# A change to a kernel

A Trainium2 kernel in Tile for eight cores. Each change is traced through the code before it is run; then its result is given, and at the end why.

## The kernel

This version passes the check below.

~~~python
from concourse import mybir
from concourse.libnrt import (
    PhysicalAddress,
    get_dma_mask_from_physical,
    logical_to_physical_core_id,
)
F32 = mybir.dt.float32
BF16 = mybir.dt.bfloat16
ACT = mybir.ActivationFunctionType
ALU = mybir.AluOpType
P = 128
NB = 8
NT = 4
NP = 8
D = 1024
HALF = D // 2
L = NT - 1
def input_shard_spec():
    return {
        "x": (("core_a", "core_b", "hbm"), None, None),
        "L0_ffn_W": (("core_a", "core_b", "hbm"), None),
        "cond_128": (("core_a", "core_b", "hbm"), None),
    }
def kernel(tc, ins, outs):
    nc = tc.nc
    x, cond = ins["x"], ins["cond_128"]
    bias, cw, ccw = ins["fside_S_0"], ins["L0_cond_weight"], ins["L0_cond_c_weight"]
    W, bf, A, Bm, ps = (ins["L0_ffn_" + k] for k in ("W", "b", "A", "B", "p_scores"))
    x, cond, bias, cw, ccw, W, bf, A, Bm, ps = (
        h[tuple(slice(None) for _ in h.shape)] for h in (x, cond, bias, cw, ccw, W, bf, A, Bm, ps)
    )
    out_rows = outs[0][:, :, :].rearrange("n c l -> (n c) l").rearrange("(r t p) j -> t p r j", r=8, t=NT)
    with (
        tc.tile_pool(name="const", bufs=1) as cp,
        tc.tile_pool(name="work", bufs=2) as wp,
        tc.psum_pool(name="psb", bufs=1) as pb,
        tc.psum_pool(name="pss", bufs=2) as psm,
        tc.manual_schedule(),
    ):
        recv = [cp.tile([P, 2, 7, HALF], BF16, name=f"recv{t}") for t in range(NT)]
        K = [[pb.tile([P, 512], F32, name=f"K{i}{j}", tag=f"K{i}{j}") for j in range(2)] for i in range(3)]
        w_nat = cp.tile([64, 16, 9], BF16, name="w_nat")
        nc.sync.dma_start(out=w_nat[:], in_=cw)
        w_mine = cp.tile([P, D], BF16, name="w_mine")
        nc.scalar.dma_start(out=w_mine[:], in_=W)
        wt_mine = cp.tile([P, NP, P], BF16, name="wt_mine")
        wT = cp.tile([P, 2, 8, 4, P], BF16, name="wT")
        warm = cp.tile([P, 512], BF16, name="warm")
        nc.vector.memset(warm[:], 0.0)
        act_warm = cp.tile([1, 8], F32, name="act_warm")
        nc.vector.memset(act_warm[:], 1.0)
        nc.scalar.activation(act_warm[:], act_warm[:], ACT.Sqrt)
        ident = cp.tile([P, P], BF16, name="ident")
        cond_sb = cp.tile([NB, 128], BF16, name="cond_sb")
        nc.gpsimd.dma_start(out=cond_sb[:], in_=cond)
        ccw_sb = cp.tile([64, 128], BF16, name="ccw_sb")
        nc.gpsimd.dma_start(out=ccw_sb[:], in_=ccw)
        nc.gpsimd.memset(ident[:], 0.0)
        nc.gpsimd.affine_select(
            out=ident[:], in_=ident[:], compare_op=ALU.not_equal, fill=1.0,
            base=0, pattern=[[-1, P]], channel_multiplier=1,
        )
        mask = cp.tile([64, 2, 4], BF16, name="mask")
        nc.gpsimd.memset(mask[:], 1.0)
        nc.gpsimd.affine_select(
            out=mask[:], in_=mask[:], compare_op=ALU.is_ge, fill=0.0,
            base=0, pattern=[[0, 2], [-16, 4]], channel_multiplier=1,
        )
        nc.gpsimd.affine_select(
            out=mask[:], in_=mask[:], compare_op=ALU.is_ge, fill=0.0,
            base=15, pattern=[[0, 2], [16, 4]], channel_multiplier=-1,
        )
        ps_sb = cp.tile([P, 1], BF16, name="ps_sb")
        nc.gpsimd.dma_start(out=ps_sb[:], in_=ps.unsqueeze(1).to_broadcast([8, 16]).unsqueeze(2))
        pair = cp.tile([P, 2, 2, 64], F32, name="pair")
        x_pad = [cp.tile([P, D + 8], BF16, name=f"x{t}") for t in range(NT)]
        ones = cp.tile([P, P], BF16, name="ones")
        nc.gpsimd.memset(ones[:], 1.0)
        minus = cp.tile([P, P], BF16, name="minus")
        nc.gpsimd.memset(minus[:], -1.0)
        odd = cp.tile([P, 1], F32, name="odd")
        for t in range(NT):
            nc.gpsimd.memset(x_pad[t][:, 0:4], 0.0)
            nc.gpsimd.memset(x_pad[t][:, D + 4 : D + 8], 0.0)
        E = cp.tile([64, 9, 8, 16], BF16, name="E")
        for eng, k0 in ((nc.vector, 0), (nc.vector, 3), (nc.vector, 6)):
            eng.tensor_tensor(
                out=E[:, k0 : k0 + 3],
                in0=w_nat[:, :, k0 : k0 + 3].rearrange("o c k -> o k c").unsqueeze(2).to_broadcast([64, 3, 8, 16]),
                in1=mask[:].rearrange("o a g -> o (a g)").unsqueeze(1).unsqueeze(3).to_broadcast([64, 3, 8, 16]),
                op=ALU.mult,
            )
        nc.vector.tensor_reduce(out=odd[:], in_=ident[:, 1::2], axis=mybir.AxisListType.X, op=ALU.add)
        with tc.collective(
            replica_groups=[list(range(8))], shared_outs=[wT[:]] + [r[:] for r in recv], sems=8 * NT + 4
        ) as cc:
            def load_x(t, eng=nc.sync):
                eng.dma_start(
                    out=x_pad[t][:, 4 : D + 4],
                    in_=x[2 * t : 2 * t + 2].rearrange("n c l -> (n c) l"),
                )
            load_x(0)
            load_x(1)
            bias_sb = cp.tile([1, 64], BF16, name="bias_sb")
            nc.sync.dma_start(out=bias_sb[:], in_=bias.unsqueeze(0))
            bf_row = cp.tile([1, D], BF16, name="bf_row")
            nc.sync.dma_start(out=bf_row[:], in_=bf.unsqueeze(0))
            a_nat = cp.tile([P, 8, NP * 16], BF16, name="a_nat")
            nc.sync.dma_start(out=a_nat[:], in_=A.rearrange("e (b p) r -> b e (p r)", p=NP))
            b_sb = cp.tile([P, D], BF16, name="b_sb")
            nc.sync.dma_start(out=b_sb[:], in_=Bm.rearrange("e r o -> (e r) o"))
            x_h = cp.tile([P, 2, HALF], BF16, name="x_h")
            bf_h = cp.tile([P, HALF], BF16, name="bf_h")
            def load_late():
                load_x(2, nc.gpsimd)
                load_x(3, nc.gpsimd)
                for h in range(2):
                    nc.gpsimd.dma_start(
                        out=x_h[:, h], in_=x[2 * L + h].rearrange("c (a l) -> a c l", a=2)
                    )
                nc.gpsimd.dma_start(
                    out=bf_h[:],
                    in_=bf.rearrange("(a l) -> a l", a=2).unsqueeze(1).to_broadcast([2, 64, HALF]),
                )
            def dummy(n, cols=512):
                for _ in range(n):
                    nc.tensor.matmul(
                        K[0][0][:, 0:cols], lhsT=warm[:, 0:P], rhs=warm[:, 0:cols], start=True, stop=True
                    )
            dummy(5)
            def share_w():
                w_ps = psm.tile([P, NP, P], BF16, name="w_ps", tag="sm")
                for p in range(NP):
                    nc.tensor.transpose(w_ps[:, p], w_mine[:, p::8], ident[:])
                nc.scalar.copy(out=wt_mine[:, 0:4], in_=w_ps[:, 0:4])
                nc.vector.tensor_copy(out=wt_mine[:, 4:8], in_=w_ps[:, 4:8])
                for k in range(2):
                    inc = cc.remote_dma_broadcast_einops(
                        wT[:, k].rearrange("b r p j -> b r (p j)"),
                        wt_mine[:, 4 * k : 4 * k + 4].rearrange("b p j -> b (p j)"),
                        remote_sem=cc.sems[8 * NT + 2 + k], repeat="R p f -> S p R f",
                    )
                    cc.wait_inc(cc.sems[8 * NT + 2 + k], inc, acquire=[wT[:, k]])
                load_late()
            def w_cols(p, c0, cn):
                return wT[:, p // 4, c0 // P : (c0 + cn) // P, p % 4, :]
            share_w()
            sent = [[] for _ in range(8)]
            cT = cp.tile([P, 72], BF16, name="cT")
            hi = cp.tile([P, 8, 64], BF16, name="hi")
            nctx = [cp.tile([P, 2, 64], BF16, name="nctx0"), cp.tile([P, 6, 64], BF16, name="nctx1")]
            def small():
                return psm.tile([P, 512], F32, name="zc", tag="sm")
            def ctx_t():
                c_ps = psm.tile([P, 72], BF16, name="c_ps", tag="sm")
                nc.tensor.transpose(c_ps[:, 0:8], cond_sb[:], ident[0:8, 0:8])
                nc.tensor.transpose(c_ps[:, 8:72], ccw_sb[:], ident[0:64, 0:64])
                nc.scalar.copy(out=cT[:], in_=c_ps[:])
            def ctx_m(n0, n1, bank):
                ctx_ps = bank[:].rearrange("p (n o) -> p n o", o=64)
                for n in range(n0, n1):
                    nc.tensor.matmul(
                        ctx_ps[:, n], lhsT=cT[:, n : n + 1].to_broadcast([P, P]), rhs=cT[:, 8:72],
                        start=n == n0, stop=False, skip_group_check=True,
                    )
                nc.tensor.matmul(
                    ctx_ps[:, n0:n1], lhsT=ones[0:1, :],
                    rhs=bias_sb[:].unsqueeze(1).to_broadcast([1, n1 - n0, 64]),
                    start=False, stop=True, skip_group_check=True,
                )
                nc.scalar.copy(out=hi[:, n0:n1], in_=ctx_ps[:, n0:n1])
                nc.vector.scalar_tensor_tensor(
                    out=nctx[n0 // 2][:], in0=hi[:, n0:n1], scalar=odd[:], in1=ctx_ps[:, n0:n1],
                    op0=ALU.mult, op1=ALU.subtract,
                )
            ctx_t()
            v_ps = psm.tile([P, 9, 64], BF16, name="v_ps", tag="sm")
            V = cp.tile([P, 9, 64], BF16, name="V")
            for r in range(9):
                nc.tensor.transpose(
                    v_ps[:, 8 - r, :], E[:, r].rearrange("o n c -> o (n c)"), ident[0:64, 0:64]
                )
            nc.scalar.copy(out=V[:], in_=v_ps[:])
            ps_f = cp.tile([P, 1], F32, name="ps_f")
            yT = [cp.tile([P, NP, P], BF16, name=f"yT{t}") for t in range(NT)]
            order = [7] + [i for i in range(16) if i not in (7, 8)] + [8]
            def conv_mm(t, cps):
                for i, s in enumerate(order):
                    p0, p1 = max(0, s - 8), min(7, s)
                    r0, npz = 8 - s + p0, p1 - p0 + 1
                    for q in range(4):
                        n2, h = q // 2, q % 2
                        rows = slice(32 * q, 32 * q + 32)
                        nc.tensor.matmul(
                            cps[n2][h][:, p0 * 32 : (p1 + 1) * 32],
                            lhsT=x_pad[t][rows, s : s + 8 * 127 + 1 : 8],
                            rhs=V[rows, r0 : r0 + npz, h * 32 : h * 32 + 32],
                            start=i == 0, stop=False, tile_position=(32 * q, 0),
                            skip_group_check=True,
                        )
                for q in range(4):
                    n2, h = q // 2, q % 2
                    rows = slice(32 * q, 32 * q + 2)
                    nc.tensor.matmul(
                        cps[n2][h][:, 0:256], lhsT=minus[rows, :],
                        rhs=nctx[min(t, 1)][rows, 2 * max(t - 1, 0) + n2, h * 32 : h * 32 + 32]
                        .unsqueeze(1).to_broadcast([2, NP, 32]),
                        start=False, stop=True, tile_position=(32 * q, 0), skip_group_check=True,
                    )
            def conv_evac(t, cps, on_act=(0, 1)):
                for q in range(4):
                    n2, h = q // 2, q % 2
                    o = n2 * 64 + h * 32
                    eng = nc.scalar.copy if q in on_act else nc.vector.tensor_copy
                    eng(
                        out=yT[t][:, :, o : o + 32],
                        in_=cps[n2][h][:, 0:256].rearrange("b (p o) -> b p o", p=NP),
                    )
            a_sb = cp.tile([P, NP, 8, 16], BF16, name="a_sb")
            def z_mm(t, bank, off, g, c0, cn):
                for p in range(NP):
                    nc.tensor.matmul(
                        bank[:, off : off + cn], lhsT=yT[t][:, p], rhs=w_cols(p, 256 * g + c0, cn),
                        start=p == 0, stop=p == NP - 1, skip_group_check=True,
                    )
            uT = [None] * NT
            def u_mm(t):
                u_ps = psm.tile([P, P], F32, name="u_ps", tag="sm")
                for p in range(NP):
                    nc.tensor.matmul(
                        u_ps[:], lhsT=a_sb[:, p].rearrange("b e r -> b (e r)"), rhs=yT[t][:, p],
                        start=p == 0, stop=p == NP - 1,
                    )
                uT[t] = wp.tile([P, P], BF16, name="uT")
                if t == 0:
                    nc.scalar.activation(uT[t][:], u_ps[:], ACT.Copy, scale=ps_f[:])
                else:
                    nc.vector.tensor_scalar(
                        out=uT[t][:], in0=u_ps[:], scalar1=ps_f[:], scalar2=None, op0=ALU.mult
                    )
            st = [cp.tile([P, 11], F32, name=f"st{t}") for t in range(NT)]
            def m_mm(t, m_ps):
                for j in range(2):
                    nc.tensor.matmul(
                        m_ps[j][:], lhsT=uT[t][:], rhs=b_sb[:, j * 512 : (j + 1) * 512],
                        start=True, stop=True,
                    )
                return m_ps
            m_sb = {}
            def m_evac(t, m_ps, step=None):
                s = st[t]
                if step != 1:
                    m_sb[t] = wp.tile([P, D], F32, name="m_sb")
                    for j in range(2):
                        js = slice(j * 512, (j + 1) * 512)
                        if t == 0 and j == 1:
                            nc.vector.tensor_copy(out=m_sb[t][:, js], in_=m_ps[j][:])
                        else:
                            nc.scalar.copy(out=m_sb[t][:, js], in_=m_ps[j][:])
                if step == 0:
                    return
                junk = wp.tile([P, D], BF16, name="junk")
                if t == 0:
                    for j in range(2):
                        js = slice(j * 512, (j + 1) * 512)
                        nc.scalar.activation(
                            junk[:, js], m_sb[t][:, js], ACT.Square, accum_out=s[:, 10 * j : 10 * j + 1]
                        )
                    nc.scalar.activation(s[:, 1:2], s[:, 0:1], ACT.Sqrt, bias=s[:, 10:11])
                else:
                    nc.scalar.activation(junk[:], m_sb[t][:], ACT.Square, accum_out=s[:, 0:1])
                    nc.scalar.activation(s[:, 1:2], s[:, 0:1], ACT.Sqrt)
                nc.gpsimd.tensor_scalar(
                    out=s[:, 2:3], in0=s[:, 1:2], scalar1=1e-6, scalar2=2.0, op0=ALU.add, op1=ALU.mult,
                )
            zb, zx = {}, {}
            def z_part(t, bank, i, c0, c1, last, between=None):
                if t not in zb:
                    zb[t] = wp.tile([P, D], F32, name="zb")
                    zx[t] = wp.tile([P, D], F32, name="zx")
                cs = slice(c0, c1)
                s = st[t]
                nc.vector.tensor_tensor(
                    out=zb[t][:, cs], in0=bank[:, 0 : c1 - c0], in1=bf_bc[:, cs], op=ALU.add
                )
                junk = wp.tile([P, 512], BF16, name="junkz")
                nc.scalar.activation(
                    junk[:, 0 : c1 - c0], zb[t][:, cs], ACT.Square, accum_out=s[:, 4 + i : 5 + i]
                )
                if last:
                    between()
                    nc.vector.tensor_tensor(out=s[:, 7:8], in0=s[:, 4:5], in1=s[:, 5:6], op=ALU.add)
                eng = nc.vector if last else nc.gpsimd
                eng.tensor_tensor(
                    out=zx[t][:, cs], in0=zb[t][:, cs], in1=x_pad[t][:, 4 + c0 : 4 + c1], op=ALU.add
                )
            o_sb = [cp.tile([P, D], BF16, name=f"o{t}") for t in range(NT)]
            def fin(t, between=lambda: None):
                s = st[t]
                nc.vector.reciprocal(s[:, 3:4], s[:, 2:3])
                nc.scalar.activation(s[:, 8:9], s[:, 6:7], ACT.Sqrt, bias=s[:, 7:8])
                nc.vector.tensor_scalar(
                    out=s[:, 9:10], in0=s[:, 8:9], scalar1=s[:, 3:4], scalar2=1.0,
                    op0=ALU.mult, op1=ALU.min,
                )
                between()
                for j in range(2):
                    js = slice(j * 512, (j + 1) * 512)
                    nc.vector.scalar_tensor_tensor(
                        out=o_sb[t][:, js], in0=m_sb[t][:, js], scalar=s[:, 9:10], in1=zx[t][:, js],
                        op0=ALU.mult, op1=ALU.add,
                    )
                send(
                    tc, cc, sent, t, False, recv[t], [(out_rows[t][:, 0, :], o_sb[t][:])],
                    [
                        (8 * t + 4 * j + q, o_sb[t][32 * q : 32 * q + 32, js], recv[t][32 * q : 32 * q + 32, j],
                         out_rows[t][32 * q : 32 * q + 32, 1:8, js])
                        for j, js in enumerate((slice(0, HALF), slice(HALF, D)))
                        for q in range(4)
                    ],
                )
            def pair_build():
                nc.gpsimd.tensor_copy(
                    out=pair[:, 0], in_=ident[:].rearrange("p (a c) -> p a c", a=2)
                )
                nc.gpsimd.tensor_copy(out=pair[:, 1, 0], in_=ident[:, 64:128])
                nc.gpsimd.tensor_copy(out=pair[:, 1, 1], in_=ident[:, 0:64])
                nc.gpsimd.tensor_tensor(
                    out=pair[:, 0], in0=pair[:, 0], in1=pair[:, 1], op=ALU.add
                )
            def pair_sum(out, col, first, last):
                nc.tensor.matmul(
                    out, lhsT=pair[:, 0].rearrange("p a c -> p (a c)"), rhs=col, start=first, stop=last,
                    skip_group_check=True,
                )
            nc.gpsimd.tensor_copy(out=ps_f[:], in_=ps_sb[:])
            nc.gpsimd.tensor_copy(out=a_sb[:], in_=a_nat[:].rearrange("b e (p r) -> b p e r", p=NP))
            pair_build()
            ctx_m(0, 2, small())
            bf_bc = cp.tile([P, D], BF16, name="bf_bc")
            for j in range(2):
                js = slice(j * HALF, (j + 1) * HALF)
                nc.tensor.matmul(K[0][j][:], lhsT=ones[0:1, :], rhs=bf_row[:, js], start=True, stop=True)
                nc.scalar.copy(out=bf_bc[:, js], in_=K[0][j][:])
            conv_mm(0, (K[1], K[2]))
            conv_evac(0, (K[1], K[2]))
            ctx_m(2, 8, K[0][1])
            conv_mm(1, (K[1], K[2]))
            conv_evac(1, (K[1], K[2]))
            u_mm(0)
            m_mm(0, K[0])
            m_evac(0, K[0])
            zA, zB = K[1]
            z_mm(0, zA, 0, 0, 0, 256)
            z_mm(0, zA, 256, 1, 0, 256)
            z_part(0, zA, 0, 0, 512, False)
            z_mm(0, zB, 0, 2, 0, 256)
            z_part(0, zB, 1, 512, 768, False)
            zC = small()
            z_mm(0, zC, 0, 3, 0, 256)
            z_part(0, zC, 2, 768, 1024, True, lambda: u_mm(1))
            fin(0)
            a, b, c = 2, 0, 1
            for t in range(1, L):
                (zA, zB), cps, m_ps = K[a], (K[b], K[c]), K[c]
                late = t == L - 1
                z_mm(t, zA, 0, 0, 0, 256)
                m_mm(t, m_ps)
                m_evac(t, m_ps)
                z_mm(t, zA, 256, 1, 0, 256)
                z_part(t, zA, 0, 0, 512, False)
                if not late:
                    conv_mm(t + 1, cps)
                z_mm(t, zB, 0, 2, 0, 256)
                if not late:
                    conv_evac(t + 1, cps)
                z_part(t, zB, 1, 512, 768, False)
                zC = small()
                z_mm(t, zC, 0, 3, 0, 256)
                if late:
                    conv_mm(t + 1, cps)
                z_part(t, zC, 2, 768, 1024, True, (lambda: None) if late else (lambda: u_mm(t + 1)))
                if late:
                    fin(t, lambda: conv_evac(t + 1, cps, (0, 2, 3)))
                else:
                    fin(t)
                    a, b, c = c, a, b
            o_h = cp.tile([P, 2, HALF], BF16, name="o_h")
            zbh = cp.tile([P, 2, HALF], F32, name="zbh")
            zxh = cp.tile([P, 2, HALF], F32, name="zxh")
            sq = [cp.tile([P, 2], F32, name=f"sq{h}") for h in range(3)]
            sh = [cp.tile([P, 2], F32, name=f"sh{h}") for h in range(2)]
            sums = [psm.tile([P, 2], F32, name=f"sums{h}", tag="sm") for h in (2, 0, 1)]
            sums = sums[1:] + sums[:1]
            def zh_mm(h, bank, k, ps=range(NP)):
                for p in ps:
                    for a in range(2):
                        nc.tensor.matmul(
                            bank[64 * a : 64 * a + 64, 0:256],
                            lhsT=yT[L][:, p, 64 * h : 64 * h + 64], rhs=w_cols(p, 512 * a + 256 * k, 256),
                            start=p == 0, stop=p == NP - 1, tile_position=(0, 64 * a),
                            skip_group_check=True,
                        )
            def zh_part(h, bank, k):
                ks = slice(256 * k, 256 * k + 256)
                nc.vector.tensor_tensor(
                    out=zbh[:, h, ks], in0=bank[:, 0:256], in1=bf_h[:, ks], op=ALU.add
                )
                if h == 0 and k == 0:
                    return
                js = slice(0, HALF) if h == 0 else ks
                junk = wp.tile([P, HALF], BF16, name="junkh")
                nc.scalar.activation(
                    junk[:, js], zbh[:, h, js], ACT.Square, accum_out=sq[h][:, k : k + 1]
                )
            def zx_part(eng, h, k):
                ks = slice(256 * k, 256 * k + 256)
                eng.tensor_tensor(
                    out=zxh[:, h, ks], in0=zbh[:, h, ks], in1=x_h[:, h, ks], op=ALU.add
                )
            def mh_mm(h, bank):
                for a in range(2):
                    nc.tensor.matmul(
                        bank[64 * a : 64 * a + 64, :], lhsT=uT[L][:, 64 * h : 64 * h + 64],
                        rhs=b_sb[:, a * HALF : (a + 1) * HALF], start=True, stop=True,
                        tile_position=(0, 64 * a), skip_group_check=True,
                    )
                junk = wp.tile([P, HALF], BF16, name="junkz")
                nc.scalar.activation(junk[:], bank[:], ACT.Square, accum_out=sq[2][:, h : h + 1])
            mn = cp.tile([P, 6], F32, name="mn")
            def mh_norm():
                nc.scalar.activation(mn[:, 0:2], sums[2][:], ACT.Sqrt)
                nc.vector.tensor_scalar(
                    out=mn[:, 2:4], in0=mn[:, 0:2], scalar1=1e-6, scalar2=2.0, op0=ALU.add, op1=ALU.mult,
                )
                nc.vector.reciprocal(mn[:, 4:6], mn[:, 2:4])
            def z_norm(h):
                s = sh[h]
                for k in range(1 - h, 2):
                    pair_sum(sums[h][:, 0:1], sq[h][:, k : k + 1], k == 1 - h, k == 1)
                nc.scalar.activation(s[:, 0:1], sums[h][:, 0:1], ACT.Sqrt)
                nc.vector.tensor_scalar(
                    out=s[:, 1:2], in0=s[:, 0:1], scalar1=mn[:, 4 + h : 5 + h], scalar2=1.0,
                    op0=ALU.mult, op1=ALU.min,
                )
            def fin_h(h, m_ps):
                s = sh[h]
                nc.vector.scalar_tensor_tensor(
                    out=o_h[:, h], in0=m_ps[:], scalar=s[:, 1:2], in1=zxh[:, h],
                    op0=ALU.mult, op1=ALU.add,
                )
                rows = out_rows[L][64 * h : 64 * h + 64]
                send(
                    tc, cc, sent, L + h, h == 1, recv[L],
                    [(rows[:, 0].rearrange("c (a l) -> a c l", a=2), o_h[:, h])],
                    [
                        (8 * L + 4 * h + q, o_h[32 * q : 32 * q + 32, h], recv[L][32 * q : 32 * q + 32, h],
                         rows[32 * (q % 2) : 32 * (q % 2) + 32, 1:8, q // 2 * HALF : (q // 2 + 1) * HALF])
                        for q in range(4)
                    ],
                )
            (zA, zB), (m0, m1), (y0, y1) = K[a], K[b], K[c]
            zh_mm(0, zA, 0)
            zh_part(0, zA, 0)
            zx_part(nc.gpsimd, 0, 0)
            u_mm(L)
            zh_mm(0, zB, 1, range(4))
            mh_mm(0, m0)
            mh_mm(1, m1)
            zh_mm(0, zB, 1, range(4, NP))
            zh_part(0, zB, 1)
            zx_part(nc.gpsimd, 0, 1)
            zh_mm(1, y0, 0, range(4))
            pair_sum(sums[2][:], sq[2][:], True, True)
            mh_norm()
            zh_mm(1, y0, 0, range(4, NP))
            z_norm(0)
            zh_part(1, y0, 0)
            zh_mm(1, y1, 1)
            fin_h(0, m0)
            zh_part(1, y1, 1)
            zx_part(nc.vector, 1, 0)
            zx_part(nc.vector, 1, 1)
            z_norm(1)
            fin_h(1, m1)
def send(tc, cc, sent, k, last, recv, own, pieces):
    nc = tc.nc
    for arm in tc.SwitchCoreId([mybir.EngineType.Pool, mybir.EngineType.SP], n=256):
        rank = arm.logical % 8
        base = arm.logical - rank
        node = arm.node_id_4
        root = logical_to_physical_core_id(base, node, trn_type="TRN2")
        if rank == 0:
            inc = 0
            for r in range(1, 8):
                ph = logical_to_physical_core_id(base + r, node, trn_type="TRN2")
                inc += bin(get_dma_mask_from_physical(ph, root)).count("1")
            if k == 0:
                cc.wait_entry_barrier(synchronizes=[recv[:]])
            for dst, src in own:
                nc.sync.dma_start(out=dst, in_=src)
            for sem, _, land, dst in pieces:
                cc.wait_inc(cc.sems[sem], inc, acquire=[land])
                nc.sync.dma_start(out=dst, in_=land)
        else:
            pa = PhysicalAddress.from_phys(root, node_id=node)
            mask = get_dma_mask_from_physical(arm.pa.phys, root)
            done = cc.sems[8 * NT + k % 2]
            for sem, src, land, _ in pieces:
                cc.remote_dma(
                    land[:, rank - 1, :], src, remote_sem=cc.sems[sem], local_sem=done,
                    pid=pa.pnc, routing_id=pa.rid, dma_engine_mask=mask,
                )
            sent[rank].append((done, bin(mask).count("1") * len(pieces), [p[1] for p in pieces]))
            while len(sent[rank]) > (0 if last else 1):
                sem, n, srcs = sent[rank].pop(0)
                cc.wait_inc(sem, n, acquire_for_writing=srcs, block_collective=True)
~~~

## The check

Each version is built for the chip and then run in the instruction-level simulator with its race detector on. The run must end, and the outputs must be finite and agree with the reference within bounds. A version can fail by a data race, a semaphore race, a deadlock, NaN or inf, wrong values, a read of memory that it has not written, or a refusal by the build. The simulator fills memory that was never written with NaN and refuses most reads of bytes that still belong to an earlier tile. Tile gives a tile its slot at its first write; tiles of one tag take their slots in the order in which the code first writes them, while other ready work may be reordered; a deadlock over slots is found when the kernel is built. The race detector takes semaphore waits and drains, with what follows from them, as order. Queue order serves between TensorE's matmuls and transposes, except in the row-tile case below; on another engine it does not order a compute instruction's write after an earlier compute instruction's read, whatever the distance. It also counts as data races, when nothing orders them, two engines on one PSUM bank and 32-partition quadrant, reads included; two matmuls from different row tiles of one tiling mode into one bank and quadrant; and two Pool instructions in which different Q7 cores both read or both write the same 16 partitions, the cores being counted from each operand's start partition. A wait on an engine's compute instruction covers its earlier compute instructions. Most reads of SBUF or PSUM bytes last written under another tensor's name are refused, padding included.

## Change 1, to the kernel above

~~~diff
--- before.py
+++ after.py
@@ -14,11 +14,13 @@
 NP = 8
 D = 1024
 HALF = D // 2
+WA = P + 16
 L = NT - 1
 def input_shard_spec():
     return {
         "x": (("core_a", "core_b", "hbm"), None, None),
         "L0_ffn_W": (("core_a", "core_b", "hbm"), None),
+        "L0_ffn_A": (("core_a", "core_b", "hbm"), None, None),
         "cond_128": (("core_a", "core_b", "hbm"), None),
     }
 def kernel(tc, ins, outs):
@@ -39,22 +41,24 @@
     ):
         recv = [cp.tile([P, 2, 7, HALF], BF16, name=f"recv{t}") for t in range(NT)]
         K = [[pb.tile([P, 512], F32, name=f"K{i}{j}", tag=f"K{i}{j}") for j in range(2)] for i in range(3)]
+        w_mine = cp.tile([P, D], BF16, name="w_mine")
+        nc.sync.dma_start(out=w_mine[:], in_=W)
         w_nat = cp.tile([64, 16, 9], BF16, name="w_nat")
         nc.sync.dma_start(out=w_nat[:], in_=cw)
-        w_mine = cp.tile([P, D], BF16, name="w_mine")
-        nc.scalar.dma_start(out=w_mine[:], in_=W)
-        wt_mine = cp.tile([P, NP, P], BF16, name="wt_mine")
-        wT = cp.tile([P, 2, 8, 4, P], BF16, name="wT")
+        a_nat = cp.tile([P, NP, 16], BF16, name="a_nat")
+        nc.scalar.dma_start(out=a_nat[:], in_=A.rearrange("e (b p) r -> b (e p) r", p=NP))
+        cond_sb = cp.tile([NB, 128], BF16, name="cond_sb")
+        nc.scalar.dma_start(out=cond_sb[:], in_=cond)
+        ccw_sb = cp.tile([64, 128], BF16, name="ccw_sb")
+        nc.scalar.dma_start(out=ccw_sb[:], in_=ccw)
+        mine = cp.tile([P, NP, WA], BF16, name="mine")
+        wT = cp.tile([P, 2, 8, 4, WA], BF16, name="wT")
         warm = cp.tile([P, 512], BF16, name="warm")
         nc.vector.memset(warm[:], 0.0)
         act_warm = cp.tile([1, 8], F32, name="act_warm")
         nc.vector.memset(act_warm[:], 1.0)
         nc.scalar.activation(act_warm[:], act_warm[:], ACT.Sqrt)
         ident = cp.tile([P, P], BF16, name="ident")
-        cond_sb = cp.tile([NB, 128], BF16, name="cond_sb")
-        nc.gpsimd.dma_start(out=cond_sb[:], in_=cond)
-        ccw_sb = cp.tile([64, 128], BF16, name="ccw_sb")
-        nc.gpsimd.dma_start(out=ccw_sb[:], in_=ccw)
         nc.gpsimd.memset(ident[:], 0.0)
         nc.gpsimd.affine_select(
             out=ident[:], in_=ident[:], compare_op=ALU.not_equal, fill=1.0,
@@ -70,30 +74,28 @@
             out=mask[:], in_=mask[:], compare_op=ALU.is_ge, fill=0.0,
             base=15, pattern=[[0, 2], [16, 4]], channel_multiplier=-1,
         )
-        ps_sb = cp.tile([P, 1], BF16, name="ps_sb")
-        nc.gpsimd.dma_start(out=ps_sb[:], in_=ps.unsqueeze(1).to_broadcast([8, 16]).unsqueeze(2))
-        pair = cp.tile([P, 2, 2, 64], F32, name="pair")
-        x_pad = [cp.tile([P, D + 8], BF16, name=f"x{t}") for t in range(NT)]
-        ones = cp.tile([P, P], BF16, name="ones")
-        nc.gpsimd.memset(ones[:], 1.0)
-        minus = cp.tile([P, P], BF16, name="minus")
-        nc.gpsimd.memset(minus[:], -1.0)
-        odd = cp.tile([P, 1], F32, name="odd")
-        for t in range(NT):
-            nc.gpsimd.memset(x_pad[t][:, 0:4], 0.0)
-            nc.gpsimd.memset(x_pad[t][:, D + 4 : D + 8], 0.0)
-        E = cp.tile([64, 9, 8, 16], BF16, name="E")
-        for eng, k0 in ((nc.vector, 0), (nc.vector, 3), (nc.vector, 6)):
-            eng.tensor_tensor(
-                out=E[:, k0 : k0 + 3],
-                in0=w_nat[:, :, k0 : k0 + 3].rearrange("o c k -> o k c").unsqueeze(2).to_broadcast([64, 3, 8, 16]),
-                in1=mask[:].rearrange("o a g -> o (a g)").unsqueeze(1).unsqueeze(3).to_broadcast([64, 3, 8, 16]),
-                op=ALU.mult,
-            )
-        nc.vector.tensor_reduce(out=odd[:], in_=ident[:, 1::2], axis=mybir.AxisListType.X, op=ALU.add)
         with tc.collective(
             replica_groups=[list(range(8))], shared_outs=[wT[:]] + [r[:] for r in recv], sems=8 * NT + 4
         ) as cc:
+            pair = cp.tile([P, 2, 2, 64], F32, name="pair")
+            x_pad = [cp.tile([P, D + 8], BF16, name=f"x{t}") for t in range(NT)]
+            ones = cp.tile([P, P], BF16, name="ones")
+            nc.gpsimd.memset(ones[:], 1.0)
+            minus = cp.tile([P, P], BF16, name="minus")
+            nc.gpsimd.memset(minus[:], -1.0)
+            odd = cp.tile([P, 1], F32, name="odd")
+            for t in range(NT):
+                nc.gpsimd.memset(x_pad[t][:, 0:4], 0.0)
+                nc.gpsimd.memset(x_pad[t][:, D + 4 : D + 8], 0.0)
+            E = cp.tile([64, 9, 8, 16], BF16, name="E")
+            for eng, k0 in ((nc.vector, 0), (nc.vector, 3), (nc.vector, 6)):
+                eng.tensor_tensor(
+                    out=E[:, k0 : k0 + 3],
+                    in0=w_nat[:, :, k0 : k0 + 3].rearrange("o c k -> o k c").unsqueeze(2).to_broadcast([64, 3, 8, 16]),
+                    in1=mask[:].rearrange("o a g -> o (a g)").unsqueeze(1).unsqueeze(3).to_broadcast([64, 3, 8, 16]),
+                    op=ALU.mult,
+                )
+            nc.vector.tensor_reduce(out=odd[:], in_=ident[:, 1::2], axis=mybir.AxisListType.X, op=ALU.add)
             def load_x(t, eng=nc.sync):
                 eng.dma_start(
                     out=x_pad[t][:, 4 : D + 4],
@@ -105,14 +107,14 @@
             nc.sync.dma_start(out=bias_sb[:], in_=bias.unsqueeze(0))
             bf_row = cp.tile([1, D], BF16, name="bf_row")
             nc.sync.dma_start(out=bf_row[:], in_=bf.unsqueeze(0))
-            a_nat = cp.tile([P, 8, NP * 16], BF16, name="a_nat")
-            nc.sync.dma_start(out=a_nat[:], in_=A.rearrange("e (b p) r -> b e (p r)", p=NP))
+            load_x(2)
+            ps_sb = cp.tile([P, 1], BF16, name="ps_sb")
+            nc.sync.dma_start(out=ps_sb[:], in_=ps.unsqueeze(1).to_broadcast([8, 16]).unsqueeze(2))
             b_sb = cp.tile([P, D], BF16, name="b_sb")
-            nc.sync.dma_start(out=b_sb[:], in_=Bm.rearrange("e r o -> (e r) o"))
             x_h = cp.tile([P, 2, HALF], BF16, name="x_h")
             bf_h = cp.tile([P, HALF], BF16, name="bf_h")
             def load_late():
-                load_x(2, nc.gpsimd)
+                nc.gpsimd.dma_start(out=b_sb[:], in_=Bm.rearrange("e r o -> (e r) o"))
                 load_x(3, nc.gpsimd)
                 for h in range(2):
                     nc.gpsimd.dma_start(
@@ -132,18 +134,19 @@
                 w_ps = psm.tile([P, NP, P], BF16, name="w_ps", tag="sm")
                 for p in range(NP):
                     nc.tensor.transpose(w_ps[:, p], w_mine[:, p::8], ident[:])
-                nc.scalar.copy(out=wt_mine[:, 0:4], in_=w_ps[:, 0:4])
-                nc.vector.tensor_copy(out=wt_mine[:, 4:8], in_=w_ps[:, 4:8])
+                nc.scalar.copy(out=mine[:, 0:4, 0:P], in_=w_ps[:, 0:4])
+                nc.vector.tensor_copy(out=mine[:, 4:8, 0:P], in_=w_ps[:, 4:8])
+                nc.vector.tensor_copy(out=mine[:, :, P:WA], in_=a_nat[:])
                 for k in range(2):
                     inc = cc.remote_dma_broadcast_einops(
                         wT[:, k].rearrange("b r p j -> b r (p j)"),
-                        wt_mine[:, 4 * k : 4 * k + 4].rearrange("b p j -> b (p j)"),
+                        mine[:, 4 * k : 4 * k + 4].rearrange("b p j -> b (p j)"),
                         remote_sem=cc.sems[8 * NT + 2 + k], repeat="R p f -> S p R f",
                     )
                     cc.wait_inc(cc.sems[8 * NT + 2 + k], inc, acquire=[wT[:, k]])
                 load_late()
             def w_cols(p, c0, cn):
-                return wT[:, p // 4, c0 // P : (c0 + cn) // P, p % 4, :]
+                return wT[:, p // 4, c0 // P : (c0 + cn) // P, p % 4, 0:P]
             share_w()
             sent = [[] for _ in range(8)]
             cT = cp.tile([P, 72], BF16, name="cT")
@@ -216,11 +219,10 @@
                         out=yT[t][:, :, o : o + 32],
                         in_=cps[n2][h][:, 0:256].rearrange("b (p o) -> b p o", p=NP),
                     )
-            a_sb = cp.tile([P, NP, 8, 16], BF16, name="a_sb")
-            def z_mm(t, bank, off, g, c0, cn):
-                for p in range(NP):
-                    nc.tensor.matmul(
-                        bank[:, off : off + cn], lhsT=yT[t][:, p], rhs=w_cols(p, 256 * g + c0, cn),
+            def z_mm(t, bank, off, c0, cn, ps=range(NP)):
+                for p in ps:
+                    nc.tensor.matmul(
+                        bank[:, off : off + cn], lhsT=yT[t][:, p], rhs=w_cols(p, c0, cn),
                         start=p == 0, stop=p == NP - 1, skip_group_check=True,
                     )
             uT = [None] * NT
@@ -228,7 +230,7 @@
                 u_ps = psm.tile([P, P], F32, name="u_ps", tag="sm")
                 for p in range(NP):
                     nc.tensor.matmul(
-                        u_ps[:], lhsT=a_sb[:, p].rearrange("b e r -> b (e r)"), rhs=yT[t][:, p],
+                        u_ps[:], lhsT=wT[:, p // 4, :, p % 4, P:WA], rhs=yT[t][:, p],
                         start=p == 0, stop=p == NP - 1,
                     )
                 uT[t] = wp.tile([P, P], BF16, name="uT")
@@ -334,7 +336,6 @@
                     skip_group_check=True,
                 )
             nc.gpsimd.tensor_copy(out=ps_f[:], in_=ps_sb[:])
-            nc.gpsimd.tensor_copy(out=a_sb[:], in_=a_nat[:].rearrange("b e (p r) -> b p e r", p=NP))
             pair_build()
             ctx_m(0, 2, small())
             bf_bc = cp.tile([P, D], BF16, name="bf_bc")
@@ -347,36 +348,37 @@
             ctx_m(2, 8, K[0][1])
             conv_mm(1, (K[1], K[2]))
             conv_evac(1, (K[1], K[2]))
+            zA, zB = K[0]
+            zC = small()
+            lo, up = range(4), range(4, NP)
+            z_mm(0, zA, 0, 0, 512, lo)
+            z_mm(0, zB, 0, 512, 256, lo)
+            z_mm(0, zC, 0, 768, 256, lo)
+            conv_mm(2, (K[1], K[2]))
+            conv_evac(2, (K[1], K[2]))
             u_mm(0)
-            m_mm(0, K[0])
-            m_evac(0, K[0])
-            zA, zB = K[1]
-            z_mm(0, zA, 0, 0, 0, 256)
-            z_mm(0, zA, 256, 1, 0, 256)
+            z_mm(0, zA, 0, 0, 512, up)
             z_part(0, zA, 0, 0, 512, False)
-            z_mm(0, zB, 0, 2, 0, 256)
+            m_mm(0, K[1])
+            m_evac(0, K[1])
+            z_mm(0, zB, 0, 512, 256, up)
             z_part(0, zB, 1, 512, 768, False)
-            zC = small()
-            z_mm(0, zC, 0, 3, 0, 256)
+            z_mm(0, zC, 0, 768, 256, up)
             z_part(0, zC, 2, 768, 1024, True, lambda: u_mm(1))
             fin(0)
             a, b, c = 2, 0, 1
             for t in range(1, L):
                 (zA, zB), cps, m_ps = K[a], (K[b], K[c]), K[c]
                 late = t == L - 1
-                z_mm(t, zA, 0, 0, 0, 256)
+                z_mm(t, zA, 0, 0, 256)
                 m_mm(t, m_ps)
                 m_evac(t, m_ps)
-                z_mm(t, zA, 256, 1, 0, 256)
+                z_mm(t, zA, 256, 256, 256)
                 z_part(t, zA, 0, 0, 512, False)
-                if not late:
-                    conv_mm(t + 1, cps)
-                z_mm(t, zB, 0, 2, 0, 256)
-                if not late:
-                    conv_evac(t + 1, cps)
+                z_mm(t, zB, 0, 512, 256)
                 z_part(t, zB, 1, 512, 768, False)
                 zC = small()
-                z_mm(t, zC, 0, 3, 0, 256)
+                z_mm(t, zC, 0, 768, 256)
                 if late:
                     conv_mm(t + 1, cps)
                 z_part(t, zC, 2, 768, 1024, True, (lambda: None) if late else (lambda: u_mm(t + 1)))
~~~

### Trace

1. Hunks, in order.
- `WA = P + 16` and a shard spec for `L0_ffn_A`.
- Head: W and cw on sync; A shard, cond and ccw on scalar; `mine` [P,8,144]; `wT` [P,2,8,4,144].
- `pair`, `x_pad`, `ones`, `minus`, `odd`, `E` and their writers move inside `tc.collective`.
- `load_x(2)` and `ps_sb` go to sync; `b_sb` goes to gpsimd in `load_late`.
- `share_w` also packs A; `w_cols` takes `0:P`.
- `a_sb` goes; `u_mm` reads `wT[..., P:WA]`; `z_mm` takes a `ps` range.
- Tile 0's z is split into `lo`/`up` on K[0] and `sm`; conv 2 runs early on K[1], K[2].

2. Is the A shard the right size? x is indexed up to `x[2*L + h]`, row 7, so it is 8 rows per core; W is a [128, 1024] shard. `a_nat` in the old code had e = 8, so each core now gets [1, 1024, 16]. `"e (b p) r -> b (e p) r"` gives [128, 8, 16], which equals the tile. Merging (e p) has e of size 1, whose stride does not matter to the addresses; whether the view code merges a unit dim of another stride is not printed.

3. Layout. d = 8b + p in A, as in `w_mine[:, p::8]` and in yT (partition b, slot p). The copy `mine[:, :, P:WA]` from `a_nat` puts A[rank, 8b+p, r] at columns 128..143. The broadcast with `"R p f -> S p R f"` places the sender at index R, the same index that gives W row block c0 // P. So `wT[:, p // 4, :, p % 4, P:WA]` runs over (e, r), e outer: the column order that `a_sb[:, p]` gave. For p = 5 it reads half 1, slot 1; for p = 7, half 1, slot 3. uT's partitions stay (e r), matching `b_sb` and `ps_f`.

4. Is the broadcast source complete? For k = 0 it reads `mine[:, 0:4]`, 4·144 = 576 contiguous elements. Columns 0:128 come from the ACT copy, 128:144 from VectorE's second write. For k = 1 both come from VectorE. All three writes are issued before the loop, under the name `mine`, so the tile dependencies cover them. The destination per rank is 576 elements too. `inc` comes from the call and goes straight to `wait_inc`, with `acquire=[wT[:, k]]` covering the A columns. No byte of wT read by u_mm is left unwritten.

5. Legality of the new stationary operand: [128, 8, 16], steps 576 and 1 element, bf16. The Trainium skill says that a compute operand is a start address with step/count pairs, dim 0 giving the partitions; 576 fits the 16-bit step and nothing runs past the row. Output is 128 partitions, 128 columns. The moving operand `w_cols` already has two free dims against a flat output. The builder's own test on a two-level lhsT is not printed; nothing shown refuses it.

6. Space per partition: wT 16384 to 18432, mine 2048 to 2304, a_nat 2048 to 256, a_sb 2048 removed. Net −1536 bytes.

7. DMA moves. The Trainium skill says that a casting DMA must come from GpSimd. cond, ccw and ps were only loaded there before; could they be fp32? x, W, cw, bias, bf, A and Bm all load into BF16 from sync or scalar in the passing code, so the inputs seen there are bf16. The dtype of the other three is not printed, so a small doubt stays. `ps_sb` keeps its access pattern, 128 single elements, far below 65,535 descriptors. `b_sb` is first read by `m_mm(0)`, after its load in the code, and tracked.

8. The moved block: E is written before `v_ps` transposes read it; `ones` before `ctx_m`; `odd` before `nctx`; `x_pad` margins before `conv_mm(0)`. Pad columns and DMA columns 4..D+3 are disjoint. The memsets all start at partition 0 on Pool, so no Q7 core changes its partitions. Nothing in the block waits on another core, and the broadcast still follows it.

9. PSUM in the new tile 0 section. zA, zB = K[0]. K[0][0] was last read by the bf_bc copy, K[0][1] by `ctx_m(2, 8, K[0][1])`'s copy and its scalar_tensor_tensor; the p = 0 matmuls are ordered after these reads. With `lo`, p = 0 has start=True, p = 3 leaves the group open. Does anything clear those banks before p = 4? Between them come conv 2 on K[1], K[2], `u_mm(0)` in an `sm` slot and, for zB and zC, `m_mm(0)` on K[1]. Nothing writes K[0] or zC's bank, so the has_written bits stand; p = 7 closes. zA is one 512-column group, 2048 bytes, exactly one bank; w_cols gives [128, 4, 128] = 512.

10. Slots of `sm` (two): w_ps, c_ps, v_ps, ctx's zc, then zC(0) at `lo`, u_ps(0), u_ps(1), zC(1). Could an open zC block u_mm? u_ps(0) needs the slot of ctx's zc or v_ps, both already read. u_ps(1) is written in `between`, after the zb add has read zC(0), and u_ps(0) was read by the ACT scaling. zC(1) then finds a released slot. No cycle, as PE never waits for a reader placed behind it.

11. Conv 2 on K[1], K[2]: starts after `conv_evac(1)`. Its four row tiles q write `cps[n2][h]`, four different banks, so no two row tiles share one. It reads x_pad[2], loaded on sync, and nctx[1] slots 2·1 + n2 = 2, 3, written by `ctx_m(2, 8)`. m_mm(0) takes K[1] after `conv_evac(2)` read it. 

12. Loop. t = 1: a, b, c = 2, 0, 1, so z on K[2] (conv 2 evacuated), m on K[1] (m_evac(0) copied to m_sb). u_mm(2) uses yT[2], already evacuated. t = 2: a, b, c = 1, 2, 0: z on K[1], m on K[0], conv 3 on K[2], K[0] after m_evac. The tail gets K[1], K[2], K[0] as before. z_mm calls with c0 = 0, 256, 512, 768 equal the old 256·g. `zh_mm` still uses `w_cols` with 512a + 256k.

13. Vector and scalar work in tile 0 changes order only: z_part 0 writes st column 4, m_evac columns 0, 10, 1, 2; of these fin reads column 2, afterwards. The `wp` tags keep their first-write order per tag and at most two live tiles.

14. Weighing: no ordering, slot or value fault follows. The riskiest new access is u_mm's read of A from wT; `acquire=[wT[:, k]]` and the full-width 576-element broadcast close it. Remaining doubt is a builder refusal over the two-level lhsT, the unit-dim merge or a dtype. The forecast is that it passes.

Verdict before the run: it passes the check (chance of passing: 77 in 100).

### Result

The version was refused by the build.

~~~text
AssertionError: matmul: the stationary operand (lhsT) lowers to [[9216, 128], [576, 8], [1, 16]], which must be a [K, M] pattern with exactly one free dimension (got 3 dims including the partition dim); slice or rearrange lhsT so its free dims merge (the compiler back end: "RHS AP can only have one free dimension")
~~~

## Trying a fix

Step 5 of the trace names this operand and leaves the two-level lhsT in doubt. The message settles it: [576, 8] is the step over e, four slots of WA = 144; [1, 16] is r. They would merge only with an e step of 16. Change 1 set this off by dropping `a_sb`. The repair can supply a packed (e r) run: `a_sb` again, filled from the broadcast `wT`.

~~~diff
--- before.py
+++ after.py
@@ -226,4 +226,5 @@
                         start=p == 0, stop=p == NP - 1, skip_group_check=True,
                     )
+            a_sb = cp.tile([P, NP, 8, 16], BF16, name="a_sb")
             uT = [None] * NT
             def u_mm(t):
@@ -231,5 +232,5 @@
                 for p in range(NP):
                     nc.tensor.matmul(
-                        u_ps[:], lhsT=wT[:, p // 4, :, p % 4, P:WA], rhs=yT[t][:, p],
+                        u_ps[:], lhsT=a_sb[:, p].rearrange("b e r -> b (e r)"), rhs=yT[t][:, p],
                         start=p == 0, stop=p == NP - 1,
                     )
@@ -338,4 +339,9 @@
             nc.gpsimd.tensor_copy(out=ps_f[:], in_=ps_sb[:])
             pair_build()
+            for k in range(2):
+                nc.gpsimd.tensor_copy(
+                    out=a_sb[:, 4 * k : 4 * k + 4],
+                    in_=wT[:, k, :, :, P:WA].rearrange("b e p r -> b p e r"),
+                )
             ctx_m(0, 2, small())
             bf_bc = cp.tile([P, D], BF16, name="bf_bc")
~~~

The lhsT of `u_mm` becomes 128 adjacent elements, one free dimension. Each Pool copy reads [128, 4, 8, 16] with steps 144, 576, 1 and waits for its half's announced count. Pool has issued this core's broadcasts before, so no cycle arises, and both copies start at partition 0. `a_sb` adds 2048 bytes, 512 above the passing kernel. What remains is a fault in the new tile 0 order that the refusal hid. Chance of passing: 82 in 100.

The patched version passed the check.

The run confirms that the packed operand builds and that the new tile 0 order passes; nothing was run on a chip. It does not test the two Pool copies singly. The patch cures the fault. It gives up the direct read of A from `wT`, and Pool's later work, such as the `zx` adds, queues behind copies that wait for the broadcasts. The copies could also sit on VectorE, ahead of `u_mm(0)`.

## Why change 1 failed

In a matmul without a `perf_mode`, like these, the stationary operand must lower to `[K, M]`: the partition dim and exactly one free dim after merging. The rule comes from the builder's message. Before the change, `a_sb[:, p]` met it: the tile `[P, NP, 8, 16]` keeps r innermost and e directly outside it, so `"b e r -> b (e r)"` gives one dim of 128. The Pool copy out of `a_nat` made that layout.

On a chip. The build refuses this version, so no program exists and nothing reaches a chip.

The trace in hindsight. Step 5 went wrong. It formed the right pattern, then closed with "nothing shown refuses it". It relied on the general step/count encoding of an operand and on the moving operand: "`w_cols` already has two free dims". That analogy assumed both matmul operands obey one rule. For `w_cols` the operand is `rhs`; none of the lhsT operands of the passing kernel keeps two unmergeable free dims: the slices of `yT`, `uT`, `warm`, `ones` and `minus`, the strided `x_pad` and the broadcast `cT` each have one, and `pair[:, 0]` and `a_sb[:, p]` are flattened by rearrange.

The removed line showed the need, since it flattened (e r) before the matmul. Step 6 counted `a_sb` only as 2048 bytes freed. Step 14 named the two-level lhsT as a remaining doubt, yet forecast a pass. The patched version passed with the packed tile restored and the rest of the change kept.

To carry over. When a change points a matmul's lhsT at a new view of a tile, compute the step and count of each free dim and check that they merge into one; a two-dim rhs that builds says nothing about lhsT.
